# Layer-0 row maxima of the adjacency matrix: computed per block inside the attention phase instead of all up front in the projection phase

A Trainium2 kernel in raw Bass, reviewed for correctness before it was run.

## The reference

~~~python
import numpy as np
import jax
import jax.numpy as jnp
def _softmax(x, axis=-1):
    return jax.nn.softmax(x, axis=axis)
def _gelu(x):
    return jax.nn.gelu(x, approximate=True)
def _silu(x):
    return jax.nn.silu(x)
def _sigmoid(x):
    return jax.nn.sigmoid(x)
def _layernorm(x, axis=-1, eps=1e-5):
    m = jnp.mean(x, axis=axis, keepdims=True)
    v = jnp.var(x, axis=axis, keepdims=True)
    return (x - m) / jnp.sqrt(v + eps)
def _scatter_add(tgt, idx, src, axis=0):
    return tgt.at[idx].add(src)
def _segment_sum(src, seg, n):
    return jax.ops.segment_sum(src, seg, n)
kernel_name = 'mk_adj_preln_d2_adj_512_b33270'
def setup_inputs(seed: int = 0):
    np.random.seed(seed)
    _w = jnp.asarray
    def _rec_inputs():
        import jax
        import jax.numpy as jnp
        _gk = jax.random.key(seed)
        x = -0.0005207 + 1.001 * jax.random.normal(jax.random.fold_in(_gk, 1), (4096, 512), jnp.float32)
        _a = jax.random.bernoulli(jax.random.fold_in(_gk, 2), 0.00195312, (4096, 4096))
        _a = jnp.logical_or(_a, jnp.swapaxes(_a, -1, -2))
        _a = jnp.logical_or(_a, jnp.eye(4096, dtype=bool))
        _af = _a.astype(jnp.float32)
        _af = _af * jax.random.uniform(jax.random.fold_in(_gk, 3), (4096, 4096), jnp.float32, 0.05, 1e+09)
        adj = _af
        return x, adj
    x, adj = _rec_inputs()
    def _L0_gnn_setup():
        import jax, jax.numpy as jnp
        import numpy as np
        N, IN_DIM, H, D = (4096, 512, 8, 64)
        NEG = -1000000000.0
        key = jax.random.key(seed)
        k1, k2, k3, k4, k5, k6 = jax.random.split(key, 6)
        data = jax.random.normal(k1, (N, IN_DIM), dtype=jnp.float32)
        r = jax.random.uniform(k2, (N, N), dtype=jnp.float32)
        connectivity = jnp.where(r < 0.05, 0.0, NEG).astype(jnp.float32)
        lim_w = float(np.sqrt(6.0 / (IN_DIM + H * D)))
        W = jax.random.uniform(k3, (H * D, IN_DIM), jnp.float32, -lim_w, lim_w)
        b = jnp.zeros((H * D,), jnp.float32)
        lim_p = float(np.sqrt(6.0 / (H * D + 1)))
        src_proj = jax.random.uniform(k4, (1, H, D), jnp.float32, -lim_p, lim_p)
        trg_proj = jax.random.uniform(k5, (1, H, D), jnp.float32, -lim_p, lim_p)
        return {'data': data, 'connectivity': connectivity, 'W': W, 'b': b, 'src_proj': src_proj, 'trg_proj': trg_proj}
    _L0_gnn_all = _L0_gnn_setup()
    _L0_gnn_in = {k: v for k, v in _L0_gnn_all.items() if k in ('W', 'b', 'src_proj', 'trg_proj', )}
    del _L0_gnn_all
    def _L1_gnn_setup():
        import jax, jax.numpy as jnp
        import numpy as np
        N = 4096
        INPUT_DIM = 512
        KEY_DIM = 64
        OUT_DIM = 512
        N_HEADS = 8
        def _xavier_normal(key, shape, gain):
            fan_in, fan_out = (shape[-2], shape[-1])
            std = gain * (2.0 / (fan_in + fan_out)) ** 0.5
            return jax.random.normal(key, shape, dtype=jnp.float32) * std
        key = jax.random.key(seed)
        kx, ka, kk, kq, kv, ko = jax.random.split(key, 6)
        gain = 2.0 ** 0.5
        node_matrix = jax.random.normal(kx, (N, INPUT_DIM), dtype=jnp.float32)
        adjacency_matrix = jax.random.randint(ka, (N, N), 0, 2).astype(jnp.float32)
        Wks = _xavier_normal(kk, (N_HEADS, INPUT_DIM, KEY_DIM), gain)
        Wqs = _xavier_normal(kq, (N_HEADS, INPUT_DIM, KEY_DIM), gain)
        Wvs = _xavier_normal(kv, (N_HEADS, INPUT_DIM, KEY_DIM), gain)
        Wo = _xavier_normal(ko, (N_HEADS, KEY_DIM, OUT_DIM), gain)
        return {'node_matrix': node_matrix, 'adjacency_matrix': adjacency_matrix, 'Wks': Wks, 'Wqs': Wqs, 'Wvs': Wvs, 'Wo': Wo}
    _L1_gnn_all = _L1_gnn_setup()
    _L1_gnn_in = {k: v for k, v in _L1_gnn_all.items() if k in ('Wks', 'Wqs', 'Wvs', 'Wo', )}
    del _L1_gnn_all
    return {
        "x": x,
        "adj": adj,
        "L0_gnn_W": _L0_gnn_in["W"],
        "L0_gnn_b": _L0_gnn_in["b"],
        "L0_gnn_src_proj": _L0_gnn_in["src_proj"],
        "L0_gnn_trg_proj": _L0_gnn_in["trg_proj"],
        "L1_gnn_Wks": _L1_gnn_in["Wks"],
        "L1_gnn_Wqs": _L1_gnn_in["Wqs"],
        "L1_gnn_Wvs": _L1_gnn_in["Wvs"],
        "L1_gnn_Wo": _L1_gnn_in["Wo"],
    }
def reference(x, adj, L0_gnn_W, L0_gnn_b, L0_gnn_src_proj, L0_gnn_trg_proj, L1_gnn_Wks, L1_gnn_Wqs, L1_gnn_Wvs, L1_gnn_Wo):
    import jax
    import jax.numpy as jnp
    def _L0_gnn_ref(data, connectivity, W, b, src_proj, trg_proj):
        import jax, jax.numpy as jnp
        import numpy as np
        N, IN_DIM, H, D = (4096, 512, 8, 64)
        NEG = -1000000000.0
        data1 = (data @ W.T + b).reshape(N, H, D)
        src = jnp.einsum('nhd,xhd->nh', data1, src_proj)
        trg = jnp.einsum('nhd,xhd->nh', data1, trg_proj)
        e = src.T[:, :, None] + trg.T[:, None, :]
        e = jnp.where(e >= 0, e, 0.01 * e)
        e = e + connectivity[None, :, :]
        scores = jax.nn.softmax(e, axis=-1)
        out = jnp.einsum('hnm,hmd->hnd', scores, data1.transpose(1, 0, 2))
        out = out.transpose(1, 0, 2).reshape(N, H * D)
        return out
    def _L1_gnn_ref(node_matrix, adjacency_matrix, Wks, Wqs, Wvs, Wo):
        import jax, jax.numpy as jnp
        import numpy as np
        N = 4096
        INPUT_DIM = 512
        KEY_DIM = 64
        OUT_DIM = 512
        N_HEADS = 8
        def _xavier_normal(key, shape, gain):
            fan_in, fan_out = (shape[-2], shape[-1])
            std = gain * (2.0 / (fan_in + fan_out)) ** 0.5
            return jax.random.normal(key, shape, dtype=jnp.float32) * std
        n = adjacency_matrix.shape[0]
        adj = jnp.maximum(adjacency_matrix, jnp.eye(n, dtype=adjacency_matrix.dtype))
        keys = jnp.einsum('nj,hjk->hnk', node_matrix, Wks)
        queries = jnp.einsum('nj,hjk->hnk', node_matrix, Wqs)
        values = jnp.einsum('nj,hjk->hnk', node_matrix, Wvs)
        key_dim = Wks.shape[-1]
        atts = jnp.einsum('hqk,hmk->hqm', queries, keys) / key_dim ** 0.5
        atts = atts - 1e+16 * (1.0 - adj)[None, :, :]
        atts = jax.nn.softmax(atts, axis=-1)
        return jnp.einsum('hqm,hmk,hko->qo', atts, values, Wo)
    h = jnp.maximum(_layernorm(x, axis=-1), 0.0)
    x = x + _L0_gnn_ref(h, adj, L0_gnn_W, L0_gnn_b, L0_gnn_src_proj, L0_gnn_trg_proj)
    h = jnp.maximum(_layernorm(x, axis=-1), 0.0)
    x = x + _L1_gnn_ref(h, adj, L1_gnn_Wks, L1_gnn_Wqs, L1_gnn_Wvs, L1_gnn_Wo)
    return x
_drawn_inputs = setup_inputs
def setup_inputs(seed=0):
    import zlib
    import numpy as np
    out = dict(_drawn_inputs(seed))
    spreads = {'L0_gnn_b': (0.0, 0.1)}
    factors = {}
    for name, (base, spread) in spreads.items():
        noise = np.random.default_rng([zlib.crc32(name.encode()), seed]).standard_normal(out[name].shape)
        drawn = base * np.exp(spread * noise) if base else spread * noise
        out[name] = jnp.asarray(drawn.astype(out[name].dtype))
    for name, factor in factors.items():
        out[name] = (out[name] * factor).astype(out[name].dtype)
    return out
~~~

## The kernel before

This version passed the check below.

Parts that the change does not touch are left out, as marked.

~~~python
import math
from contextlib import ExitStack
import concourse.bass as bass
from concourse import mybir
F32 = mybir.dt.float32
F16 = mybir.dt.float16
BF16 = mybir.dt.bfloat16
ALU = mybir.AluOpType
ACT = mybir.ActivationFunctionType
AX = mybir.AxisListType
P = 128
N = 4096
F = 512
H = 8
D = 64
HP = H // 2
NT = N // P
KC = F // P
QB = 512
NB = N // QB
SUB = QB // P
EPS = 1e-5
G_RING = 8
P_RING = 8
DEN = 32
QUAD = P // DEN
QK_SCALE = 256.0
W_SCALE = 256.0
H_SCALE = 16.0
TERMS = ((0, 0), (0, 1), (1, 0))
C_ROW = 4096.0
CREDIT = 2 * HP * NT
T_FLOOR = -70.0
VK = 2 * D + 2
VL = D + 2
def wait_apart(eng, sem, value, passed):
    eng.wait_ge(sem, value)
    eng.sem_inc(passed, 1)
def layer0_project(nc, T, DR):
    with ExitStack() as ctx:
        def sb(name, shape, dt=F32):
            return ctx.enter_context(nc.sbuf_tensor(name, shape, dt))
        def pb(name, shape, dt=F32):
            return ctx.enter_context(nc.psum_tensor(name, shape, dt))
        def sem(name):
            return ctx.enter_context(nc.semaphore("a_" + name))
        rows = [sb(f"a_rows{s}", [P, N]) for s in range(SUB)]
        xg = sb("a_xg", [P, SUB, F])
        h = sb("a_h", [P, SUB, F])
# ... lines 50 to 58 left out
        bp = sb("a_bp", [2 * H, 1])
        stats = sb("a_stats", [P, SUB, 6])
        mv = sb("a_mv", [P, SUB, 2])
        std = sb("a_std", [P, SUB])
        rstd = sb("a_rstd", [P, SUB])
        nmr = sb("a_nmr", [P, SUB])
        eps = sb("a_eps", [P, 1])
        st = sb("a_st", [2 * H, QB])
        r_sb = sb("a_r", [H, QB])
        am_row = sb("a_am_row", [NT, P])
        tc = sb("a_tc", [P, SUB, H])
        tz = sb("a_tz", [P, SUB, H])
        w = sb("a_w", [P, SUB, H])
        tp = [pb(f"a_tp{i}", [P, QB]) for i in range(2)]
        vp = [pb(f"a_vp{i}", [P, F]) for i in range(SUB)]
        stp = pb("a_stp", [2 * H, QB])
        small = pb("a_small", [P, 3, P])
        tq = small[:, 0, 0:SUB * 2 * H].rearrange("p (s k) -> p s k", s=SUB)
        setup, amp = small[:, 1, 0:KC * 2 * H], small[0:NT, 2, :]
        s_passed = sem("waits_passed")
        s_w = sem("w_in")
        s_row = [sem(f"row_in{s}") for s in range(SUB)]
        s_x = [sem(f"x_in{s}") for s in range(SUB)]
        s_rank = sem("row_ranked")
        s_wh = sem("weights_high")
        s_ws = sem("weights_split")
        s_hTh = sem("hT_high")
        s_tc = sem("t_clamped")
# ... lines 87 to 96 left out
        s_stp = sem("st_psum")
        s_st = sem("st")
        s_tq = sem("t_columns")
        s_wv = sem("wv")
        s_r = sem("r")
        s_rout = sem("r_stored")
        s_vp = sem("v_psum")
        s_v = sem("v_done")
        s_vw = sem("v_weighted")
        s_amp = sem("amax_transposed")
        s_am = sem("amax_row")
        s_amout = sem("amax_stored")
        block = ctx.enter_context(nc.Block())
        @block.sync
        def _(sp):
            sp.dma_start(T["identf"][:, :], DR["identf"]).then_inc(s_w, 16)
            sp.dma_start(T["identb"][:, :], DR["identb"]).then_inc(s_w, 16)
            sp.dma_start(wT[:, :, :], DR["W0T"].rearrange("(c p) n -> p c n", p=P)).then_inc(s_w, 16)
            sp.dma_start(wn[:, :, :], DR["W0"].rearrange("(c p) n -> p c n", p=P)).then_inc(s_w, 16)
            sp.dma_start(pj[:, :, :], DR["proj"].rearrange("(c p) n -> p c n", p=P)).then_inc(s_w, 16)
            sp.dma_start(bcol[:, :], DR["bcol"]).then_inc(s_w, 16)
            sp.dma_start(bias[:, :], DR["b"].partition_broadcast(P)).then_inc(s_w, 16)
            sp.sem_inc(s_rank, SUB)
            with sp.Fori(0, NB) as g:
                for s in range(SUB):
                    sp.wait_ge(s_rank, g * SUB + (s + 1))
                    sp.dma_start(rows[s][:, :], DR["adj"][bass.ds(g * QB + s * P, P), :]).then_inc(s_row[s], 16)
            sp.wait_ge(s_am, 1)
            sp.dma_start(DR["amax"].rearrange("(t p) -> t p", p=P), am_row[:, :]).then_inc(s_amout, 16)
            sp.wait_ge(s_amout, 16)
        def load_x(pool, g):
            for s in range(SUB):
                wait_apart(pool, s_h, g * SUB + (s + 1), s_passed)
                pool.dma_start(xg[:, s, :], DR["x"][bass.ds(g * QB + s * P, P), :]).then_inc(s_x[s], 16)
        def in_blocks(eng, body):
            with eng.Fori(0, NB - 1) as g:
                body(g, False)
            body(NB - 1, True)
        @block.gpsimd
        def _(pool):
            pool.memset(eps[:, :], EPS).then_inc(s_eps, 1)
            pool.sem_inc(s_h, SUB)
            load_x(pool, 0)
            pool.memset(T["V"][:, :, :, D:D + 2], 0.0).then_inc(s_vw, 1)
            def weigh_v(g, s):
                pool.wait_ge(s_v, g * SUB + (s + 1 + SUB))
                rows = T["V"][:, bass.ds(g * SUB + s, 1), :, :].rearrange("p a h k -> p (a h) k")
                nc.gpsimd.tensor_tensor(rows[:, :, 0:D], rows[:, :, 0:D], w[:, s, :].unsqueeze(2).to_broadcast([P, H, D]),
                                        ALU.mult).then_inc(s_vw, 1)
            def body(g, last):
                if not last:
                    load_x(pool, g + 1)
                pool.wait_ge(s_wv, g * 4 + 8)
# ... lines 150 to 153 left out
        def _(dve):
            dve.wait_ge(s_set, 1)
            nc.vector.tensor_copy(wpj[:, :, :], setup.rearrange("p (c k) -> p c k", c=KC)).then_inc(s_setc, 1)
            dve.wait_ge(s_set, 2)
            nc.vector.tensor_copy(bp[:, :], setup[0:2 * H, 0:1]).then_inc(s_setc, 1)
            dve.wait_ge(s_wh, 1)
            nc.vector.scalar_tensor_tensor(out=wS[:, 1, :, :], in0=wT[:, :, :], scalar=W_SCALE, in1=wS[:, 0, :, :],
# ... lines 161 to 167 left out
            def aggregate(g):
                wait_apart(dve, s_chain, g * (SUB + 1) + SUB, s_passed)
                for s in range(SUB):
                    nc.vector.bn_aggr(mv[:, s, :], stats[:, s, :]).then_inc(s_mv, 1)
            def norm(g):
                dve.wait_ge(s_std, g + 1)
                nc.vector.reciprocal(rstd[:, :], std[:, :]).then_inc(s_chain, 1)
                dve.wait_ge(s_chain, g * (SUB + 1) + (SUB + 1))
                nc.vector.scalar_tensor_tensor(out=nmr[:, :], in0=mv[:, :, 0], scalar=-1.0, in1=rstd[:, :],
                                               op0=ALU.mult, op1=ALU.mult).then_inc(s_norm, 1)
            def rank(g, s):
                dve.wait_ge(s_row[s], g * 16 + 16)
                nc.vector.reduce_max(T["amax"][:, bass.ds(g * SUB + s, 1)], rows[s][:, :], AX.X).then_inc(s_rank, 1)
            def store_v(g, s):
                dve.wait_ge(s_vp, g * SUB + (s + 1))
                rows = T["V"][:, bass.ds(g * SUB + s, 1), :, :].rearrange("p a h k -> p (a h) k")
                nc.vector.scalar_tensor_tensor(out=rows[:, :, 0:D], in0=vp[s][:, :].rearrange("p (h k) -> p h k", h=H),
                                               scalar=1.0 / (W_SCALE * H_SCALE),
                                               in1=bias[:, :].rearrange("p (h k) -> p h k", h=H),
                                               op0=ALU.mult, op1=ALU.add).then_inc(s_v, 1)
            def clamp_t(g):
                dve.wait_ge(s_tq, g + 1)
# ... lines 190 to 197 left out
            norm(0)
            def body(g, last):
                for c in range(KC):
                    dve.wait_ge(s_hTh, g * KC + (c + 1))
                    nc.vector.scalar_tensor_tensor(out=hT[:, 1, c, :], in0=tp[c % 2][:, :], scalar=H_SCALE, in1=hT[:, 0, c, :],
                                                   op0=ALU.mult, op1=ALU.subtract).then_inc(s_hT, 1)
                rank(g, 0)
                if not last:
                    for s in range(SUB):
                        bn(g + 1, s)
# ... lines 208 to 210 left out
                clamp_t(g)
                rank(g, 1)
                if not last:
                    norm(g + 1)
                store_v(g, 2)
                store_v(g, 3)
                rank(g, 2)
                rank(g, 3)
            in_blocks(dve, body)
            dve.wait_ge(s_amp, 1)
            nc.vector.tensor_copy(am_row[:, :], amp).then_inc(s_am, 1)
        @block.scalar
        def _(act):
            act.wait_ge(s_w, 16 * 7)
            nc.scalar.activation(wS[:, 0, :, :], wT[:, :, :], ACT.Copy, scale=W_SCALE).then_inc(s_wh, 1)
            act.wait_ge(s_setc, 2)
            nc.scalar.activation(wpjS[:, 0, :, :], wpj[:, :, :], ACT.Copy, scale=W_SCALE).then_inc(s_wh, 1)
            act.wait_ge(s_eps, 1)
            act.sem_inc(s_rout, 16)
            act.sem_inc(s_wv, 4)
            def root(g):
                act.wait_ge(s_mv, g * SUB + SUB)
# ... lines 233 to 239 left out
            relu(0)
            def body(g, last):
                for c in range(KC):
                    act.wait_ge(s_tp, g * KC + (c + 1))
# ... lines 244 to 250 left out
                act.wait_ge(s_r, g + 1)
                act.dma_start(DR["r"][:, bass.ds(g * QB, QB)], r_sb[:, :]).then_inc(s_rout, 16)
                act.wait_ge(s_tc, g * 2 + 2)
                nc.scalar.activation(T["u"][:, bass.ds(g * SUB, SUB), :], tc[:, :, :], ACT.Exp, scale=-0.99).then_inc(s_wv, 1)
                act.wait_ge(s_vw, g * SUB + 1)
                nc.scalar.activation(w[:, :, :], tz[:, :, :], ACT.Exp, scale=0.99).then_inc(s_wv, 1)
# ... lines 257 to 266 left out
        def _(pe):
# ... lines 268 to 280 left out
            pe.wait_ge(s_ws, 2)
            def body(g, last):
                for c in range(KC):
                    if c == 0:
                        pe.wait_ge(s_h, g * SUB + 2 * SUB)
                    pe.wait_ge(s_hT, g * KC + (c + 1))
                    for s in range(SUB):
                        mm = nc.tensor.transpose(tp[c % 2][:, s * P:(s + 1) * P], h[:, s, c * P:(c + 1) * P],
                                                 T["identf"][:, :])
                    mm.then_inc(s_tp, 1)
                pe.wait_ge(s_hT, g * KC + KC + 2)
                for c in range(KC):
                    for i, j in TERMS:
                        mm = nc.tensor.matmul(stp[:, :], wpjS[:, i, c, :], hT[:, j, c, :],
                                              start=(c == 0 and i == j == 0), stop=(c == KC - 1 and i == 1))
                mm.then_inc(s_stp, 1)
                for s in range(SUB):
                    pe.wait_ge(s_v, g * SUB + (s + 1))
                    for c in range(KC):
                        for i, j in TERMS:
                            mm = nc.tensor.matmul(vp[s][:, :], hT[:, i, c, s * P:(s + 1) * P], wS[:, j, c, :],
                                                  start=(c == 0 and i == j == 0), stop=(c == KC - 1 and i == 1))
                    mm.then_inc(s_vp, 1)
                    if s == 1:
                        wait_apart(pe, s_st, g + 1, s_passed)
                        for u in range(SUB):
                            mm = nc.tensor.transpose(tq[:, u, :], st[:, u * P:(u + 1) * P], T["identf"][0:2 * H, 0:2 * H])
                        mm.then_inc(s_tq, 1)
            in_blocks(pe, body)
            pe.wait_ge(s_rank, SUB + NT)
            nc.tensor.transpose(amp, T["amax"][:, :], T["identf"][:, :]).then_inc(s_amp, 1)
def layer0_attention(nc, T, DR):
    PAIR = 2
    LOADS = NT // PAIR
    STAGES = 4
    A_RING = 2
    P_STEPS = 2
    LIFTED = 1
    HV = H - LIFTED
    SHIFT_AHEAD = 3
    BANKS = HP + 1
    COPY_STEP, STORE_LOAD = 1, 9
    TURN_STEPS = (3, 5, 7, 9, 11)
    FIN_LAG = 2
    with ExitStack() as ctx:
        def sb(name, shape, dt=F32):
            return ctx.enter_context(nc.sbuf_tensor(name, shape, dt))
        def pb(name, shape, dt=F32):
            return ctx.enter_context(nc.psum_tensor(name, shape, dt))
        def sem(name):
            return ctx.enter_context(nc.semaphore("b_" + name))
        R = sb("b_R", [P, 2, H, QB])
        am = sb("b_am", [P, 2, QB])
        stage = sb("b_stage", [P, STAGES, PAIR, QB])
        PT = sb("b_P", [P, P_STEPS, H, QB])
        AS = sb("b_AS", [P, P_STEPS, QB])
        G = sb("b_G", [P, P_STEPS, LIFTED, QB])
        nu = sb("b_nu", [P, NT, LIFTED])
        oT = sb("b_oT", [P, BANKS, QB])
        rden = sb("b_rden", [P, SUB, HP, 2])
        o = sb("b_o", [P, 2, SUB, P])
        xg = sb("b_xg", [P, SUB, F])
        acc = [pb(f"b_acc{i}", [P, QB]) for i in range(HP)]
        den = pb("b_den", [P, QB])
        A = [pb(f"b_A{i}", [P, QB]) for i in range(A_RING)]
        turned = pb("b_turned", [P, QB])
        banks = [*acc, den]
        s_passed = sem("waits_passed")
        s_zero = sem("den_zeroed")
        s_am = [sem(f"amax_in{i}") for i in range(2)]
        s_R = [sem(f"r_in{i}") for i in range(2)]
        s_stage = [sem(f"adj_in{i}") for i in range(STAGES)]
        s_sub = sem("adj_shifted")
        s_exp = sem("adj_exp")
        s_expS = sem("adj_exp_sbuf")
# ... lines 356 to 358 left out
        s_P = sem("p_by_vector")
        s_Pp = sem("p_by_gpsimd")
        s_used = sem("p_used")
        s_copy = sem("acc_copied")
        s_turn = sem("acc_transposed")
        s_rd = sem("den_inverted")
        s_o = sem("o_scaled")
        s_fin = sem("x1_part_done")
        s_x = sem("x_in")
        s_out = sem("x1_stored")
        block = ctx.enter_context(nc.Block())
        def each_block(eng, body):
            body(0, 0, 0, True, False)
            with eng.Fori(0, NB // 2 - 1) as i:
                body(i * 2 + 1, i, 1, False, False)
                body(i * 2 + 2, i + 1, 0, False, False)
            body(NB - 1, NB // 2 - 1, 1, False, True)
        @block.sync
        def _(sp):
            def load_r(nb, par):
                sp.dma_start(am[:, par, :], DR["amax"][bass.ds(nb * QB, QB)].partition_broadcast(P)).then_inc(s_am[par], 16)
                for h in range(H):
                    sp.dma_start(R[:, par, h, :], DR["r"][h, bass.ds(nb * QB, QB)].partition_broadcast(P)).then_inc(s_R[par], 16)
            def load_a(nb, k):
                src = DR["adjT"][k * PAIR * P:(k + 1) * PAIR * P, bass.ds(nb * QB, QB)]
                sp.dma_start(stage[:, k % STAGES, :, :], src.rearrange("(m p) n -> p m n", p=P)).then_inc(s_stage[k % STAGES], 16)
            def store(nb):
                wait_apart(sp, s_fin, nb * HP + 2 * HP, s_passed)
                sp.dma_start(DR["x1"][bass.ds(nb * QB, QB), :].rearrange("(s p) f -> p s f", p=P), xg[:, :, :]).then_inc(s_out, 16)
                wait_apart(sp, s_out, nb * 16 + 16, s_passed)
            load_r(0, 0)
            def body(nb, half, par, first, last):
                for k in range(LOADS):
                    if not (first and k < STAGES):
                        wait_apart(sp, s_exp, nb * NT + (PAIR * (k - STAGES) + PAIR), s_passed)
                        wait_apart(sp, s_expS, nb * NT + (PAIR * (k - STAGES) + PAIR), s_passed)
                    load_a(nb, k)
                    if k == STAGES and not last:
                        if not first:
                            wait_apart(sp, s_sub, nb * NT, s_passed)
                            wait_apart(sp, s_P, nb * (NT * HV), s_passed)
                            wait_apart(sp, s_gap, nb * (NT * LIFTED), s_passed)
                        load_r(nb + 1, 1 - par)
                    if k == STORE_LOAD:
                        if not first:
                            store(nb - 1)
                        sp.dma_start(xg[:, :, :], DR["x"][bass.ds(nb * QB, QB), :].rearrange("(s p) f -> p s f", p=P)).then_inc(s_x, 16)
            each_block(sp, body)
            store(NB - 1)
        @block.gpsimd
        def _(pool):
            pool.sem_inc(s_fin, HP)
            def shift_adj(nb, half, par, m):
                if m == 0:
                    pool.wait_ge(s_am[par], half * 16 + 16)
                if m % PAIR == 0:
                    k = m // PAIR
                    pool.wait_ge(s_stage[k % STAGES], nb * (16 * LOADS // STAGES) + 16 * (k // STAGES + 1))
                tile = stage[:, m // PAIR % STAGES, m % PAIR, :]
                nc.gpsimd.tensor_tensor(tile, tile, am[:, par, :], ALU.subtract).then_inc(s_sub, 1)
            def add_o(nb, hp):
                if hp == 0:
# ... lines 421 to 424 left out
            def mask_lifted(nb, m, first):
# ... lines 426 to 428 left out
                for i in range(LIFTED):
                    pool.wait_ge(s_G, nb * (NT * LIFTED) + (m * LIFTED + i + 1))
                    nc.gpsimd.tensor_tensor(PT[:, m % P_STEPS, HV + i, :], G[:, m % P_STEPS, i, :], AS[:, m % P_STEPS, :],
                                            ALU.mult).then_inc(s_Pp, 1)
            def body(nb, half, par, first, last):
                for m in range(NT):
                    if m == 0:
# ... lines 436 to 446 left out
        def _(act):
            act.wait_ge(s_nu, 1)
            def exp_adj(nb, m, first):
                act.wait_ge(s_sub, nb * NT + (m + 1))
                if not (first and m < A_RING):
                    act.wait_ge(s_P, nb * (NT * HV) + (m - A_RING + 1) * HV)
# ... lines 453 to 467 left out
            def copy_acc(nb, b):
# ... lines 469 to 471 left out
                nc.scalar.activation(oT[:, b, :], banks[b][:, :], ACT.Copy).then_inc(s_copy, 1)
            def body(nb, half, par, first, last):
                for m in range(NT):
                    exp_adj(nb, m, first)
# ... lines 476 to 483 left out
        def _(dve):
            nc.vector.memset(den[:, :], 0.0).then_inc(s_zero, 1)
            dve.sem_inc(s_o, 1)
            nc.vector.tensor_scalar(nu[:, :, :], T["u"][:, :, HV:H], -1.0, None, ALU.mult).then_inc(s_nu, 1)
            def finish(nb, b):
                dve.wait_ge(s_turn, nb * BANKS + (b + 1 + BANKS))
                if b == 0:
                    view = turned[:, :].rearrange("p (s i j) -> p s i j", s=SUB, i=HP)
                    nc.vector.reciprocal(rden[:, :, :, :], view[:, :, :, 0:2]).then_inc(s_rd, 1)
                    return
                hp = b - 1
                dve.wait_ge(s_fin, nb * HP + (hp + 3))
                dve.wait_ge(s_rd, nb + 1)
                nc.vector.tensor_tensor(o[:, hp % 2, :, :].rearrange("p s (x d) -> p s x d", x=2),
                                        turned[:, :].rearrange("p (s x d) -> p s x d", s=SUB, x=2),
                                        rden[:, :, hp, :].unsqueeze(3).to_broadcast([P, SUB, 2, D]), ALU.mult).then_inc(s_o, 1)
            def body(nb, half, par, first, last):
                for m in range(NT):
                    if m == 0:
                        dve.wait_ge(s_R[par], half * (16 * H) + 16 * H)
                    dve.wait_ge(s_exp, nb * NT + (m + 1))
                    if not (first and m < P_STEPS):
                        dve.wait_ge(s_used, nb * NT + (m - P_STEPS + 1))
                    for h in range(HV):
                        nc.vector.scalar_tensor_tensor(out=PT[:, m % P_STEPS, h, :], in0=R[:, par, h, :],
                                                       scalar=T["u"][:, m, h:h + 1], in1=A[m % A_RING][:, :],
                                                       op0=ALU.max, op1=ALU.mult).then_inc(s_P, 1)
                    if not first and m - FIN_LAG in TURN_STEPS:
                        finish(nb - 1, TURN_STEPS.index(m - FIN_LAG))
            each_block(dve, body)
            for b in range(BANKS):
                finish(NB - 1, b)
        @block.tensor
        def _(pe):
            pe.wait_ge(s_zero, 1)
            pe.sem_inc(s_turn, BANKS)
            def turn(nb, b):
                pe.wait_ge(s_copy, nb * BANKS + BANKS)
# ... lines 522 to 525 left out
                for s in range(SUB):
                    mm = nc.tensor.transpose(turned[:, s * P:(s + 1) * P], oT[:, (b - 1) % BANKS, s * P:(s + 1) * P], T["identf"][:, :])
                mm.then_inc(s_turn, 1)
            def body(nb, half, par, first, last):
                for m in range(NT):
                    for h in range(H):
# ... lines 532 to 554 left out
def layer1_project(nc, T, DR):
    RING = 4
    UNSCALE = QK_SCALE / (W_SCALE * H_SCALE)
    PAIRS = 2 * HP
    with ExitStack() as ctx:
        def sb(name, shape, dt=F32):
            return ctx.enter_context(nc.sbuf_tensor(name, shape, dt))
        def pb(name, shape, dt=F32):
            return ctx.enter_context(nc.psum_tensor(name, shape, dt))
        def sem(name):
            return ctx.enter_context(nc.semaphore("c_" + name))
# ... lines 566 to 568 left out
        W = [sb(f"c_w{x}", [P, KC, F]) for x in "qkv"]
        WS = [sb(f"c_w{x}S", [P, 2, KC, F], F16) for x in "qkv"]
# ... lines 571 to 581 left out
        vp = [pb(f"c_vp{i}", [P, F]) for i in range(2)]
        s_passed = sem("waits_passed")
        s_w = sem("w_in")
        s_x = [sem(f"x_in{s}") for s in range(SUB)]
# ... lines 586 to 607 left out
        def _(sp):
# ... lines 609 to 613 left out
            with sp.Fori(0, NB) as g:
                for j in range(PAIRS):
                    sp.wait_ge(s_lo, g * PAIRS + (j + 1))
                    row, i, to = (j % HP) * P, j % RING, "qk"[j // HP]
                    for half, tile in (("h", hi), ("l", lo)):
                        sp.dma_start(DR[to + half][row:row + P, bass.ds(g * QB, QB)], tile[:, i, :]).then_inc(s_qout[i], 16)
                for s in range(SUB):
                    sp.wait_ge(s_v, g * SUB + (s + 3))
# ... lines 622 to 625 left out
            sp.wait_ge(s_vout, 16 * SUB * (NB + 1))
        def in_blocks(eng, body):
            with eng.Fori(0, NB - 1) as g:
                body(g, False)
            body(NB - 1, True)
        @block.gpsimd
        def _(pool):
# ... lines 633 to 637 left out
            with pool.Fori(0, NB) as g:
                for s in range(SUB):
                    wait_apart(pool, s_h, g * SUB + (s + 1), s_passed)
                    pool.dma_start(xg[:, s, :], DR["x1"][bass.ds(g * QB + s * P, P), :]).then_inc(s_x[s], 16)
        @block.vector
        def _(dve):
# ... lines 644 to 646 left out
            def aggregate(g):
                wait_apart(dve, s_chain, g * (SUB + 1) + SUB, s_passed)
                for s in range(SUB):
                    nc.vector.bn_aggr(mv[:, s, :], stats[:, s, :]).then_inc(s_mv, 1)
# ... lines 651 to 660 left out
            for i in range(3):
                dve.wait_ge(s_wh, i + 1)
                nc.vector.scalar_tensor_tensor(out=WS[i][:, 1, :, :], in0=W[i][:, :, :], scalar=W_SCALE, in1=WS[i][:, 0, :, :],
                                               op0=ALU.mult, op1=ALU.subtract).then_inc(s_ws, 1)
            def body(g, last):
                for c in range(KC):
                    dve.wait_ge(s_hTh, g * KC + (c + 1))
# ... lines 668 to 686 left out
        def _(act):
# ... lines 688 to 701 left out
            for s in range(SUB):
                relu(0, s)
            def body(g, last):
                for c in range(KC):
                    act.wait_ge(s_tp, g * KC + (c + 1))
# ... lines 707 to 722 left out
        def _(pe):
            pe.wait_ge(s_ws, 3)
            pe.sem_inc(s_hT, KC)
            pe.sem_inc(s_v, 2)
            def body(g, last):
                pe.wait_ge(s_h, g * SUB + 2 * SUB)
                for c in range(KC):
# ... lines 730 to 753 left out
def layer1_attention(nc, T, DR):
    TILES = 2 * HP * NT
    PAIR = 2 * NT
    STEPS = HP * NT
    LAG = 2
    F_RING, H_RING = 4, 8
    H_STEPS = H_RING // 2
    GROUPS = 4
    PER = NT // GROUPS
    MC = N // QB
    GUARDS = 2 * SUB * MC
    CW = 1024
    CH = N // CW
    CHUNKS = SUB * CH
    M1_USES = HP + SUB
    ROW_OPS = CH + 2
    MASK_OPS = 1 + SUB * ROW_OPS
    FIRST_G, LAST_G = 5, 29
    MT_STEP = 10
    K = D + 1
    COPY_STEP, NORM_STEP, TURN_STEP, BACK_STEP, WO_STEP, STORE_STEP = LAG, 3, 5, 7, 11, 28
    EXP_SCALE = 1.0 / (QK_SCALE * QK_SCALE * D ** 0.5)
    P_SHIFT = math.log(4096.0) / EXP_SCALE
    MASK_FLOOR = -32768.0 / EXP_SCALE
# ... lines 778 to 792 left out
    AHEAD = NT - MT_STEP
# ... lines 794 to 815 left out
    FIRST_C, LAST_C = (HP - 2) * NT + 20, (HP - 1) * NT + 5
    CHUNK_STEPS = [*range(FIRST_C, FIRST_C + CHUNKS - CH), *range(LAST_C, LAST_C + CH)]
    POOL_SLOTS = (0, 1, 2, 3)
    PER_RING = (F_RING - len(POOL_SLOTS), len(POOL_SLOTS))
    SPLITS = tuple(n * TILES // F_RING for n in PER_RING)
# ... lines 821 to 824 left out
    with ExitStack() as ctx:
        def sb(name, shape, dt=F32):
            return ctx.enter_context(nc.sbuf_tensor(name, shape, dt))
        def pb(name, shape, dt=F32):
            return ctx.enter_context(nc.psum_tensor(name, shape, dt))
        def sem(name):
            return ctx.enter_context(nc.semaphore("d_" + name))
        KA = sb("d_KA", [P, 2, 2, N], F16)
        KB = sb("d_KB", [P, 2, N], F16)
        V = sb("d_V", [P, NT, 2, VK], F16)
        QA = sb("d_QA", [P, 2, 2, QB], F16)
        QL = sb("d_QL", [P, 2, 2, QB], F16)
        MR = sb("d_MR", [P, SUB, N], BF16)
        MT = sb("d_MT", [P, NT, QB], BF16)
# ... lines 839 to 841 left out
        PF = sb("d_PF", [P, F_RING, QB])
        PH = sb("d_PH", [P, H_RING, QB], F16)
        PL = sb("d_PL", [P, H_RING, QB], F16)
# ... lines 845 to 861 left out
        misc0h = misc0[:, :].bitcast(BF16)
        s_passed = sem("waits_passed")
        s_const = sem("const_in")
        s_set = sem("constants_set")
# ... lines 866 to 898 left out
        def load_q(sp, par, hp, nb):
            for x in range(2):
                row = (2 * hp + x) * D
                for half in range(2):
                    sp.dma_start(QA[half * D:(half + 1) * D, par, x, :], DR["qh"][row:row + D, bass.ds(nb * QB, QB)]).then_inc(s_Q[par], 16)
                sp.dma_start(QL[0:D, par, x, :], DR["ql"][row:row + D, bass.ds(nb * QB, QB)]).then_inc(s_Q[par], 16)
        def load_kb(sp, hp, i):
            cols = slice(i * PER * P, (i + 1) * PER * P)
# ... lines 907 to 909 left out
        def load_v(sp, hp, i):
            rows = slice(i * PER * P, (i + 1) * PER * P)
            sp.dma_start(V[:, i * PER:(i + 1) * PER, :, :].rearrange("p m a n -> p m (a n)"),
                         DR["v1"][hp, rows, :].rearrange("(m p) k -> p m k", p=P)).then_inc(s_V[i], 16)
        def load_diagonals(sp, nb):
            for s in range(SUB):
                rows = bass.ds(nb * QB + s * P, P)
                sp.dma_start(dblk[:, s, :], DR["adj"][rows, bass.ds(nb * QB + s * P, P)]).then_inc(s_dblk, 16)
        def load_chunk(sp, nb, ci):
            s, c = divmod(ci, CH)
            sp.dma_start(stage[:, ci % 2, :], DR["adj"][bass.ds(nb * QB + s * P, P), c * CW:(c + 1) * CW]).then_inc(s_stage[ci % 2], 16)
        def chunk_done(ci):
            return 1 + ROW_OPS * (ci // CH) + ci % CH + 1
        @block.sync
        def _(sp):
# ... lines 925 to 931 left out
            for ci in range(2, CHUNKS):
                sp.wait_ge(s_mk, chunk_done(ci - 2))
                load_chunk(sp, 0, ci)
            for i in range(GROUPS):
                load_kb(sp, 0, i)
                load_v(sp, 0, i)
            def store(nb):
                wait_apart(sp, s_m1, nb * M1_USES + (M1_USES + 1), s_passed)
                sp.dma_start(DR["out"][bass.ds(nb * QB, QB), :].rearrange("(s p) f -> p s f", p=P), xr[:, :, :]).then_inc(s_out, 16)
                wait_apart(sp, s_out, nb * 16 + 16, s_passed)
            def body(nb, first):
                for hp in range(HP):
                    nxt, par = (hp + 1) % HP, (hp + 1) % 2
                    for mb in range(NT):
                        step = hp * NT + mb
                        if mb == 0:
                            wait_apart(sp, s_S, nb * TILES + (hp * PAIR + CREDIT), s_passed)
                            load_q(sp, par, nxt, nb if hp < HP - 1 else (nb + 1) % NB)
                            load_ka(sp, par, nxt)
# ... lines 951 to 958 left out
                        if step == FIRST_C - 3:
                            wait_apart(sp, s_mk, nb * MASK_OPS + MASK_OPS, s_passed)
                            load_diagonals(sp, (nb + 1) % NB)
                            chunks = range(2)
                        else:
                            chunks = [CHUNK_STEPS.index(step) + 2] if step in CHUNK_STEPS[:CHUNKS - 2] else []
                        for ci in chunks:
                            done = chunk_done(ci - 2) if ci >= 2 else chunk_done(CHUNKS + ci - 2) - MASK_OPS
                            wait_apart(sp, s_mk, nb * MASK_OPS + (MASK_OPS + done), s_passed)
                            load_chunk(sp, (nb + 1) % NB, ci)
                        if step == STORE_STEP:
                            if not first:
                                store(nb - 1)
                            sp.dma_start(xr[:, :, :], DR["x1"][bass.ds(nb * QB, QB), :].rearrange("(s p) f -> p s f", p=P)).then_inc(s_x, 16)
            body(0, True)
            with sp.Fori(0, NB - 1) as i:
# ... lines 975 to 980 left out
            for i in range(GROUPS):
                sp.wait_ge(s_KB[i], 32 * (HP * NB + 1))
                sp.wait_ge(s_V[i], 16 * (HP * NB + (1 if i < GROUPS - 1 else 0)))
        def split(eng, engine, nb, t):
            engine.wait_ge(s_P, nb * TILES + (CREDIT + t + 1))
            eng.tensor_tensor(PL[:, t % H_RING, :], PF[:, t % F_RING, :], PH[:, t % H_RING, :],
# ... lines 987 to 1041 left out
        def _(dve):
# ... lines 1043 to 1053 left out
            def mask_setup(nb):
                nc.vector.tensor_scalar(brow[:, :], T["amax"][:, bass.ds(nb * SUB, SUB)], 1.0, None,
                                        ALU.max).then_inc(s_mk, 1)
            def mask_chunk(run, nb, ci):
                s, c = divmod(ci, CH)
                at = run * MASK_OPS + chunk_done(ci)
                dve.wait_ge(s_stage[ci % 2], run * (16 * CHUNKS // 2) + 16 * (ci // 2 + 1))
                dve.wait_ge(s_mk, at - 1)
                nc.vector.tensor_scalar(MR[:, s, c * CW:(c + 1) * CW], stage[:, ci % 2, :], brow[:, s:s + 1], MASK_FLOOR,
# ... lines 1063 to 1065 left out
                dve.wait_ge(s_dblk, run * (16 * SUB) + 16 * SUB)
                nc.vector.tensor_tensor(dblk[:, s, :], dblk[:, s, :], T["identf"][:, :], ALU.max).then_inc(s_mk, 1)
                dve.wait_ge(s_mk, at + 1)
                nc.vector.tensor_scalar(MR[:, s, bass.ds(nb * QB + s * P, P)], dblk[:, s, :], brow[:, s:s + 1], MASK_FLOOR,
                                        ALU.is_lt, ALU.mult).then_inc(s_mk, 1)
            def guard(it, gi, mask_count=None):
# ... lines 1072 to 1074 left out
                if gi >= 2 or not isinstance(it, int):
                    dve.wait_ge(s_gm, it * GUARDS + (gi - 1))
                wait_apart(dve, s_G, it * GUARDS + (gi + 1), s_passed)
                nc.vector.tensor_tensor_reduce(out=junk[:, gi % 2, :], in0=gd[gi % 2][:, :], in1=MR[:, s, c * QB:(c + 1) * QB],
                                               scale=1.0, scalar=-3.0e38, op0=ALU.add, op1=ALU.max,
                                               accum_out=gm[:, s, c:c + 1]).then_inc(s_gm, 1)
                if c == MC - 1 and s == SUB - 1:
                    dve.wait_ge(s_gm, it * GUARDS + (gi + 1))
                    nc.vector.reduce_max(cm[:, :], gm[:, :, :], AX.X).then_inc(s_cm, 1)
                    dve.wait_ge(s_cm, it * 2 + (x + 1))
                    if not (isinstance(it, int) and it == 0 and x == 0):
# ... lines 1086 to 1159 left out
        def _(pe):
# ... lines 1161 to 1165 left out
            def guard(it, par, gi, count):
# ... lines 1167 to 1173 left out
                nc.tensor.matmul(gd[gi % 2][:, :], QA[:, par, x, s * P:(s + 1) * P], KA[:, par, x, c * QB:(c + 1) * QB],
                                 start=True, stop=True).then_inc(s_G, 1)
            def crow(it, x, uses):
                pe.wait_ge(s_cmh, it * 2 + (x + 1))
# ... lines 1178 to 1188 left out
            def scores(nb, hp, mb, x):
# ... lines 1190 to 1193 left out
                nc.tensor.matmul(bank, KB[:, x, mb * P:(mb + 1) * P], QL[:, par, x, :], start=False, stop=False)
                nc.tensor.matmul(bank, T["identb"][:, :], MT[:, mb, :], start=False, stop=True).then_inc(s_S, 1)
            def products(nb, step):
                hp, mb = divmod(step, NT)
# ... lines 1198 to 1298 left out
def build(nc, DR):
    with ExitStack() as ctx:
        def sb(name, shape, dt=F32):
            return ctx.enter_context(nc.sbuf_tensor(name, shape, dt))
        T = {
# ... lines 1304 to 1306 left out
        with ExitStack() as layer0:
            def sb0(name, shape, dt=F32):
                return layer0.enter_context(nc.sbuf_tensor(name, shape, dt))
# ... lines 1310 to 1315 left out
_SCRATCH = [("amax", (N,), F32), ("r", (H, N), F32), ("x1", (N, F), F32), ("v1", (HP, N, 2 * VK), F16),
            ("qh", (F, N), F16), ("ql", (F, N), F16), ("kh", (F, N), F16), ("kl", (F, N), F16)]
def kernel(**inputs):
# ... lines 1319 to 1336 left out
    DR = {k[3:]: nc.dram_tensor(k, v.shape, mybir.dt.from_np(v.dtype), kind="ExternalInput").ap() for k, v in arrays.items()}
    DR |= {k: nc.dram_tensor(f"scratch_{k}", shape, dt, kind="Internal").ap() for k, shape, dt in _SCRATCH}
    DR["out"] = nc.dram_tensor("out_dram", (N, F), F32, kind="ExternalOutput").ap()
# ... lines 1340 to 1342 left out
~~~

## The change

The projection phase used to stream all 4096 adjacency rows through SBUF only to take row maxima. It now ranks just the first block of 512 rows and writes those maxima straight to DRAM, without the PE transpose. The attention phase ranks block nb+1 while it works on block nb: the sync engine loads sixteen 1024-column chunks into a four-slot ring, VectorE reduces each chunk, and a final reduce fills four columns of `T["amax"]`. Those columns are stored to DRAM and broadcast back as the next block's shift row, so the adjacency traffic and the reductions overlap with attention work.

~~~diff
--- before.py
+++ after.py
@@ -64,18 +64,17 @@
         nmr = sb("a_nmr", [P, SUB])
         eps = sb("a_eps", [P, 1])
         st = sb("a_st", [2 * H, QB])
         r_sb = sb("a_r", [H, QB])
-        am_row = sb("a_am_row", [NT, P])
         tc = sb("a_tc", [P, SUB, H])
         tz = sb("a_tz", [P, SUB, H])
         w = sb("a_w", [P, SUB, H])
         tp = [pb(f"a_tp{i}", [P, QB]) for i in range(2)]
         vp = [pb(f"a_vp{i}", [P, F]) for i in range(SUB)]
         stp = pb("a_stp", [2 * H, QB])
-        small = pb("a_small", [P, 3, P])
+        small = pb("a_small", [P, 2, P])
         tq = small[:, 0, 0:SUB * 2 * H].rearrange("p (s k) -> p s k", s=SUB)
-        setup, amp = small[:, 1, 0:KC * 2 * H], small[0:NT, 2, :]
+        setup = small[:, 1, 0:KC * 2 * H]
         s_passed = sem("waits_passed")
         s_w = sem("w_in")
         s_row = [sem(f"row_in{s}") for s in range(SUB)]
         s_x = [sem(f"x_in{s}") for s in range(SUB)]
@@ -102,10 +101,8 @@
         s_rout = sem("r_stored")
         s_vp = sem("v_psum")
         s_v = sem("v_done")
         s_vw = sem("v_weighted")
-        s_amp = sem("amax_transposed")
-        s_am = sem("amax_row")
         s_amout = sem("amax_stored")
         block = ctx.enter_context(nc.Block())
         @block.sync
         def _(sp):
@@ -115,23 +112,22 @@
             sp.dma_start(wn[:, :, :], DR["W0"].rearrange("(c p) n -> p c n", p=P)).then_inc(s_w, 16)
             sp.dma_start(pj[:, :, :], DR["proj"].rearrange("(c p) n -> p c n", p=P)).then_inc(s_w, 16)
             sp.dma_start(bcol[:, :], DR["bcol"]).then_inc(s_w, 16)
             sp.dma_start(bias[:, :], DR["b"].partition_broadcast(P)).then_inc(s_w, 16)
-            sp.sem_inc(s_rank, SUB)
-            with sp.Fori(0, NB) as g:
-                for s in range(SUB):
-                    sp.wait_ge(s_rank, g * SUB + (s + 1))
-                    sp.dma_start(rows[s][:, :], DR["adj"][bass.ds(g * QB + s * P, P), :]).then_inc(s_row[s], 16)
-            sp.wait_ge(s_am, 1)
-            sp.dma_start(DR["amax"].rearrange("(t p) -> t p", p=P), am_row[:, :]).then_inc(s_amout, 16)
+            for s in range(SUB):
+                sp.dma_start(rows[s][:, :], DR["adj"][s * P:(s + 1) * P, :]).then_inc(s_row[s], 16)
+            sp.wait_ge(s_rank, SUB)
+            sp.dma_start(DR["amax"][0:QB].rearrange("(t p) -> p t", p=P), T["amax"][:, 0:SUB],
+                         allow_slow_non_contiguous=True).then_inc(s_amout, 16)
             sp.wait_ge(s_amout, 16)
         def load_x(pool, g):
             for s in range(SUB):
                 wait_apart(pool, s_h, g * SUB + (s + 1), s_passed)
                 pool.dma_start(xg[:, s, :], DR["x"][bass.ds(g * QB + s * P, P), :]).then_inc(s_x[s], 16)
         def in_blocks(eng, body):
-            with eng.Fori(0, NB - 1) as g:
-                body(g, False)
+            body(0, False)
+            with eng.Fori(0, NB - 2) as i:
+                body(i + 1, False)
             body(NB - 1, True)
         @block.gpsimd
         def _(pool):
             pool.memset(eps[:, :], EPS).then_inc(s_eps, 1)
@@ -175,10 +171,11 @@
                 dve.wait_ge(s_chain, g * (SUB + 1) + (SUB + 1))
                 nc.vector.scalar_tensor_tensor(out=nmr[:, :], in0=mv[:, :, 0], scalar=-1.0, in1=rstd[:, :],
                                                op0=ALU.mult, op1=ALU.mult).then_inc(s_norm, 1)
             def rank(g, s):
-                dve.wait_ge(s_row[s], g * 16 + 16)
-                nc.vector.reduce_max(T["amax"][:, bass.ds(g * SUB + s, 1)], rows[s][:, :], AX.X).then_inc(s_rank, 1)
+                if isinstance(g, int) and g == 0:
+                    dve.wait_ge(s_row[s], 16)
+                    nc.vector.reduce_max(T["amax"][:, s:s + 1], rows[s][:, :], AX.X).then_inc(s_rank, 1)
             def store_v(g, s):
                 dve.wait_ge(s_vp, g * SUB + (s + 1))
                 rows = T["V"][:, bass.ds(g * SUB + s, 1), :, :].rearrange("p a h k -> p (a h) k")
                 nc.vector.scalar_tensor_tensor(out=rows[:, :, 0:D], in0=vp[s][:, :].rearrange("p (h k) -> p h k", h=H),
@@ -216,10 +213,8 @@
                 store_v(g, 3)
                 rank(g, 2)
                 rank(g, 3)
             in_blocks(dve, body)
-            dve.wait_ge(s_amp, 1)
-            nc.vector.tensor_copy(am_row[:, :], amp).then_inc(s_am, 1)
         @block.scalar
         def _(act):
             act.wait_ge(s_w, 16 * 7)
             nc.scalar.activation(wS[:, 0, :, :], wT[:, :, :], ACT.Copy, scale=W_SCALE).then_inc(s_wh, 1)
@@ -306,10 +301,8 @@
                         for u in range(SUB):
                             mm = nc.tensor.transpose(tq[:, u, :], st[:, u * P:(u + 1) * P], T["identf"][0:2 * H, 0:2 * H])
                         mm.then_inc(s_tq, 1)
             in_blocks(pe, body)
-            pe.wait_ge(s_rank, SUB + NT)
-            nc.tensor.transpose(amp, T["amax"][:, :], T["identf"][:, :]).then_inc(s_amp, 1)
 def layer0_attention(nc, T, DR):
     PAIR = 2
     LOADS = NT // PAIR
     STAGES = 4
@@ -319,8 +312,12 @@
     HV = H - LIFTED
     SHIFT_AHEAD = 3
     BANKS = HP + 1
     COPY_STEP, STORE_LOAD = 1, 9
+    CW = N // 4
+    CHUNKS = SUB * N // CW
+    ROW_RING = 4
+    FIRST_RANK, FIRST_LOAD, AMAX_LOAD = 4, 10, 14
     TURN_STEPS = (3, 5, 7, 9, 11)
     FIN_LAG = 2
     with ExitStack() as ctx:
         def sb(name, shape, dt=F32):
@@ -339,8 +336,10 @@
         oT = sb("b_oT", [P, BANKS, QB])
         rden = sb("b_rden", [P, SUB, HP, 2])
         o = sb("b_o", [P, 2, SUB, P])
         xg = sb("b_xg", [P, SUB, F])
+        rows = sb("b_rows", [P, ROW_RING, CW])
+        part = sb("b_part", [P, SUB, N // CW])
         acc = [pb(f"b_acc{i}", [P, QB]) for i in range(HP)]
         den = pb("b_den", [P, QB])
         A = [pb(f"b_A{i}", [P, QB]) for i in range(A_RING)]
         turned = pb("b_turned", [P, QB])
@@ -364,8 +363,12 @@
         s_rd = sem("den_inverted")
         s_o = sem("o_scaled")
         s_fin = sem("x1_part_done")
         s_x = sem("x_in")
+        s_row = [sem(f"row_in{i}") for i in range(ROW_RING)]
+        s_rank = sem("chunk_ranked")
+        s_amax = sem("rows_ranked")
+        s_amout = sem("amax_stored")
         s_out = sem("x1_stored")
         block = ctx.enter_context(nc.Block())
         def each_block(eng, body):
             body(0, 0, 0, True, False)
@@ -374,10 +377,21 @@
                 body(i * 2 + 2, i + 1, 0, False, False)
             body(NB - 1, NB // 2 - 1, 1, False, True)
         @block.sync
         def _(sp):
+            def load_am(nb, par):
+                sp.dma_start(am[:, par, :], DR["amax"][bass.ds(nb * QB, QB)].partition_broadcast(P)).then_inc(s_am[par], 16)
+            def load_rows(nb, ci):
+                s, c = divmod(ci, N // CW)
+                src = DR["adj"][bass.ds(nb * QB + s * P, P), c * CW:(c + 1) * CW]
+                sp.dma_start(rows[:, ci % ROW_RING, :], src).then_inc(s_row[ci % ROW_RING], 16)
+            def store_amax(nb):
+                wait_apart(sp, s_amax, nb + 1, s_passed)
+                sp.dma_start(DR["amax"][bass.ds(nb * QB + QB, QB)].rearrange("(t p) -> p t", p=P),
+                             T["amax"][:, bass.ds(nb * SUB + SUB, SUB)],
+                             allow_slow_non_contiguous=True).then_inc(s_amout, 16)
+                wait_apart(sp, s_amout, nb * 16 + 16, s_passed)
             def load_r(nb, par):
-                sp.dma_start(am[:, par, :], DR["amax"][bass.ds(nb * QB, QB)].partition_broadcast(P)).then_inc(s_am[par], 16)
                 for h in range(H):
                     sp.dma_start(R[:, par, h, :], DR["r"][h, bass.ds(nb * QB, QB)].partition_broadcast(P)).then_inc(s_R[par], 16)
             def load_a(nb, k):
                 src = DR["adjT"][k * PAIR * P:(k + 1) * PAIR * P, bass.ds(nb * QB, QB)]
@@ -385,8 +399,9 @@
             def store(nb):
                 wait_apart(sp, s_fin, nb * HP + 2 * HP, s_passed)
                 sp.dma_start(DR["x1"][bass.ds(nb * QB, QB), :].rearrange("(s p) f -> p s f", p=P), xg[:, :, :]).then_inc(s_out, 16)
                 wait_apart(sp, s_out, nb * 16 + 16, s_passed)
+            load_am(0, 0)
             load_r(0, 0)
             def body(nb, half, par, first, last):
                 for k in range(LOADS):
                     if not (first and k < STAGES):
@@ -394,12 +409,21 @@
                         wait_apart(sp, s_expS, nb * NT + (PAIR * (k - STAGES) + PAIR), s_passed)
                     load_a(nb, k)
                     if k == STAGES and not last:
                         if not first:
-                            wait_apart(sp, s_sub, nb * NT, s_passed)
                             wait_apart(sp, s_P, nb * (NT * HV), s_passed)
                             wait_apart(sp, s_gap, nb * (NT * LIFTED), s_passed)
                         load_r(nb + 1, 1 - par)
+                    for ci in range(2 * k - FIRST_LOAD, 2 * k - FIRST_LOAD + 2):
+                        if not last and 0 <= ci < CHUNKS:
+                            if not (first and ci < ROW_RING):
+                                wait_apart(sp, s_rank, nb * CHUNKS + (ci - ROW_RING + 1), s_passed)
+                            load_rows(nb + 1, ci)
+                    if k == AMAX_LOAD and not last:
+                        store_amax(nb)
+                        if not first:
+                            wait_apart(sp, s_sub, nb * NT, s_passed)
+                        load_am(nb + 1, 1 - par)
                     if k == STORE_LOAD:
                         if not first:
                             store(nb - 1)
                         sp.dma_start(xg[:, :, :], DR["x"][bass.ds(nb * QB, QB), :].rearrange("(s p) f -> p s f", p=P)).then_inc(s_x, 16)
@@ -496,8 +520,15 @@
                 dve.wait_ge(s_rd, nb + 1)
                 nc.vector.tensor_tensor(o[:, hp % 2, :, :].rearrange("p s (x d) -> p s x d", x=2),
                                         turned[:, :].rearrange("p (s x d) -> p s x d", s=SUB, x=2),
                                         rden[:, :, hp, :].unsqueeze(3).to_broadcast([P, SUB, 2, D]), ALU.mult).then_inc(s_o, 1)
+            def rank_chunk(nb, ci):
+                s, c = divmod(ci, N // CW)
+                dve.wait_ge(s_row[ci % ROW_RING], nb * (16 * CHUNKS // ROW_RING) + 16 * (ci // ROW_RING + 1))
+                nc.vector.reduce_max(part[:, s, c:c + 1], rows[:, ci % ROW_RING, :], AX.X).then_inc(s_rank, 1)
+                if ci == CHUNKS - 1:
+                    dve.wait_ge(s_rank, nb * CHUNKS + CHUNKS)
+                    nc.vector.reduce_max(T["amax"][:, bass.ds(nb * SUB + SUB, SUB)], part[:, :, :], AX.X).then_inc(s_amax, 1)
             def body(nb, half, par, first, last):
                 for m in range(NT):
                     if m == 0:
                         dve.wait_ge(s_R[par], half * (16 * H) + 16 * H)
@@ -507,8 +538,10 @@
                     for h in range(HV):
                         nc.vector.scalar_tensor_tensor(out=PT[:, m % P_STEPS, h, :], in0=R[:, par, h, :],
                                                        scalar=T["u"][:, m, h:h + 1], in1=A[m % A_RING][:, :],
                                                        op0=ALU.max, op1=ALU.mult).then_inc(s_P, 1)
+                    if not last and FIRST_RANK <= m < FIRST_RANK + CHUNKS:
+                        rank_chunk(nb, m - FIRST_RANK)
                     if not first and m - FIN_LAG in TURN_STEPS:
                         finish(nb - 1, TURN_STEPS.index(m - FIN_LAG))
             each_block(dve, body)
             for b in range(BANKS):
~~~

## The check

The check is the build for the chip, then a run in the instruction-level simulator with its race detector on. The run must end, and the outputs must be finite and agree with the reference within bounds. The ways it can end:

A. it passes
B. a data race: two accesses to the same memory (SBUF, PSUM or DRAM) that nothing orders, a PSUM bank conflict among them
C. a semaphore race: a wait that different increments can meet, or an increment or clear that is not ordered with a wait and can change what the wait sees
D. deadlock or hang: instructions wait on each other for ever, whether the build finds the cycle, the simulator stops, or the run times out
E. NaN or inf turns up in an output or on the way
F. wrong values: finite, but they differ from the reference by more than the check allows
G. a read of memory that was never written or still holds another tile's data, or an access out of bounds
H. the build refuses the kernel: no space, an operand or instruction that the hardware rules do not allow, or a check of the builder such as low-precision accumulation
I. the chip stops the program with an error

## The review, before the run

**Deadlock (highest risk).** VectorE now waits on loads that the sync engine issues between its own blocking waits.
- Chunk ci is loaded at k = 5 + ci//2 and ranked at m = ci + 4. The load at k waits for `s_exp` at 2k-6, so exp(2k-7), which needs the products of step 2k-9. VectorE issues those before it needs chunks 2k-10 and 2k-9, at m = 2k-6 and 2k-5.
- Ring reuse needs chunk ci-4 ranked, at m = ci, four steps earlier.
- The tight place is `store(nb - 1)` at k = 9, which waits for every `add_o` of the previous block. The last `finish` is at VectorE m = 13, after `rank_chunk` of chunk 9. Chunks 8 and 9 are issued at k = 9 before the `STORE_LOAD` branch, so `finish` can run.
- VectorE then blocks at m = 14 on chunk 10, with the products of step 14 already issued. GpSimd can therefore reach step 16, since exp(16) needs only the products of step 14. The `add_o` schedule is not shown. The old version already had to finish `add_o` around the point where `shift_adj(20)` needs load k = 10, normally step 16 or earlier. This place deserves the least trust, but it closes.
- At k = 14, `store_amax` waits for VectorE m = 19. Chunk 15 was loaded at k = 12.

**Counts.**
- Projection: the `s_rank` credit is gone. Four ranks run in the peeled `body(0, False)`, and the sync engine waits for `SUB`. Later trips have g as an expression or 7, so they skip the rank. `Fori(0, NB - 2)` with `i + 1` covers blocks 1 to 6, and block 7 follows.
- `s_row[i]` gains 4·16 = 64 per block, matching `16 * CHUNKS // ROW_RING`.
- `s_rank` gains 16 per block. The non-first wait for ci = 0 is 16nb-3, which is chunk 12 of the previous block and slot 0.
- `s_amax` and `s_amout` advance once per block for nb = 0..6.

**Races.**
- `rows`: the read follows `s_row`, and the overwrite follows `s_rank`. Each row semaphore has one load in flight.
- `part`: the final reduce waits for `nb * CHUNKS + CHUNKS`. The next block's writes follow row loads issued after the sync engine passed `s_amax`, so that reuse is ordered too.
- DRAM `amax`: `load_am` is issued only after the `s_amout` wait. Block 0 is stored and awaited before the projection block ends.
- `am`: the slot's old reader is covered by `wait_apart(sp, s_sub, nb * NT, s_passed)`, moved together with the load. GpSimd still waits on `s_am[par]`.
- `R`: its readers are still covered by `s_P` and `s_gap`. Dropping `s_sub` there loses nothing.

**Layout and initialisation.** Row t·128+p sits at `T["amax"][p, t]`, and "(t p) -> p t" writes it to the same DRAM index. The project phase fills columns 0–3 and attention fills 4–31, so layer 1's `brow` reads only written columns. The final reduce maps [P,4,4] to [P,4] along X. The largest dynamic slice is nb = 6: rows 3584–4095 and columns 28–31.

**Space.** Attention's SBUF tensors were about 114 KiB. `rows` adds 16 KiB, and the persistent tensors are about 68 KiB if V is fp32. The total is near 198 KiB, below the roughly 208 KiB that the Trainium skill's SBUF page calls usable. PSUM stays at eight banks in attention and in projection.

**Build.** `store_amax` uses a register offset on both the SBUF and the DRAM side, and a 4-byte strided destination with `allow_slow_non_contiguous=True`. It needs 512 element descriptors, far below the per-engine limit on the skill's DMA page. Both features are new in this file, so a refusal is the main remaining chance.

**Numerics.** A maximum of chunk maxima is exact, so the shift and the layer-1 mask are unchanged.

Chances: A 83%, B 3%, C 2%, D 4%, E 1%, F 1%, G 1%, H 4%, I 1%.

Forecast: A.

## The result

The version passed the check. It also gave the right result on a Trainium2 chip.

## An earlier try

An earlier version of this change deadlocked:

~~~text
DeadlockException: Deadlock detected!
simulate(): machine quiescent with 52 timeline(s) still parked — deadlock:
  core 0 I-1993: parked on SemWait { wait: SyncWait { sync_type: semaphore, id: 144, ant_name: Some("b_adj_in3"), wait_mode: sem_ge_imm, wait_value: Some(16), wait_reg: None }, receive_overhead_ns: 35 }
  core 0 I-1996: parked on DeviceAcquire { device: Engine { engine: Pool, component: WAIT_STAGE }, role: OTHER, parts: DeviceParts { mask: 65535, mode: 0 } }
  core 0 I-2965: parked on SemWait { wait: SyncWait { sync_type: semaphore, id: 152, ant_name: Some("b_p_by_gpsimd"), wait_mode: sem_ge_imm, wait_value: Some(4), wait_reg: None }, receive_overhead_ns: 8 }
  core 0 I-2966: parked on DeviceAcquire { device: Engine { engine: Activation, component: WAIT_STAGE }, role: OTHER, parts: DeviceParts { mask: 65535, mode: 0 } }
  core 0 I-2968: parked on DeviceAcquire { device: Engine { engine: Activation, component: WAIT_STAGE }, role: OTHER, parts: DeviceParts { mask: 65535, mode: 0 } }
  core 0 I-2970: parked on DeviceAcquire { device: Engine { engine: Activation, component: WAIT_STAGE }, role: OTHER, parts: DeviceParts { mask: 65535, mode: 0 } }
[cut]
~~~

From that version to this one:

~~~diff
--- before.py
+++ after.py
@@ -310,19 +310,19 @@
     P_STEPS = 2
     LIFTED = 1
     HV = H - LIFTED
     SHIFT_AHEAD = 3
     BANKS = HP + 1
     COPY_STEP, STORE_LOAD = 1, 9
     CW = N // 4
     CHUNKS = SUB * N // CW
     ROW_RING = 4
-    FIRST_RANK, AMAX_LOAD = 4, 13
+    FIRST_RANK, FIRST_LOAD, AMAX_LOAD = 4, 10, 14
     TURN_STEPS = (3, 5, 7, 9, 11)
     FIN_LAG = 2
     with ExitStack() as ctx:
         def sb(name, shape, dt=F32):
             return ctx.enter_context(nc.sbuf_tensor(name, shape, dt))
         def pb(name, shape, dt=F32):
             return ctx.enter_context(nc.psum_tensor(name, shape, dt))
         def sem(name):
             return ctx.enter_context(nc.semaphore("b_" + name))
@@ -407,20 +407,20 @@
                     if not (first and k < STAGES):
                         wait_apart(sp, s_exp, nb * NT + (PAIR * (k - STAGES) + PAIR), s_passed)
                         wait_apart(sp, s_expS, nb * NT + (PAIR * (k - STAGES) + PAIR), s_passed)
                     load_a(nb, k)
                     if k == STAGES and not last:
                         if not first:
                             wait_apart(sp, s_P, nb * (NT * HV), s_passed)
                             wait_apart(sp, s_gap, nb * (NT * LIFTED), s_passed)
                         load_r(nb + 1, 1 - par)
-                    for ci in range(2 * k, 2 * k + 2):
-                        if not last and ci < CHUNKS:
+                    for ci in range(2 * k - FIRST_LOAD, 2 * k - FIRST_LOAD + 2):
+                        if not last and 0 <= ci < CHUNKS:
                             if not (first and ci < ROW_RING):
                                 wait_apart(sp, s_rank, nb * CHUNKS + (ci - ROW_RING + 1), s_passed)
                             load_rows(nb + 1, ci)
                     if k == AMAX_LOAD and not last:
                         store_amax(nb)
                         if not first:
                             wait_apart(sp, s_sub, nb * NT, s_passed)
                         load_am(nb + 1, 1 - par)
                     if k == STORE_LOAD:
~~~

## Why

**What decided it: the row loads against the sync engine's own adjacency loads.** The earlier try loaded chunks 2k and 2k+1 at load k, and it deadlocked. The cycle can be counted in block 0 at k = 2.

- The sync engine has issued `load_a(nb, 2)`. For chunk 5 it must pass `wait_apart(sp, s_rank, nb * CHUNKS + (ci - ROW_RING + 1), s_passed)` with value 2, and `load_a(nb, 3)` comes after that in its order.
- The second `s_rank` increment is `rank_chunk` of chunk 1, at VectorE m = 5. It lies behind `dve.wait_ge(s_used, nb * NT + (m - P_STEPS + 1))`, value 4, so PE must have finished step 3.
- PE's step 3 uses all H heads, and the last one comes from GpSimd's fourth `s_Pp` increment.
- The log shows a wait on `b_adj_in3` for 16. In `shift_adj` that is load k = 3, tile m = 6. It also shows a wait on `b_p_by_gpsimd` for 4. GpSimd therefore stood at shift 6 with its fourth mask not done, which fits `SHIFT_AHEAD = 3`.

So the sync engine waited for VectorE, VectorE for PE, PE for GpSimd, and GpSimd for the load behind the sync engine's wait. The printed log is cut and does not name the engine that waits on `b_p_by_gpsimd` (the entries after it are Activation's, so it may be ScalarE), so the sync, VectorE and PE legs come from the code.

In general the try waited at load k for VectorE step 2k+1. That step needs mask 2k-1, which is behind shift 2k+2, which needs load k+1.

**The new offset.** With `FIRST_LOAD = 10`, load k brings chunks 2k-10 and 2k-9. The stricter ring wait is for chunk 2k-13, ranked at m = 2k-9. That needs mask 2k-11, behind shift 2k-8, hence load k-4, already issued. The older `s_exp` wait at the same k already covers exp(2k-7), which needs the products of step 2k-9, so the ring wait adds almost nothing.

The opposite direction also closes. VectorE needs chunk 2j at m = 2j+4, loaded at k = 5+j. The sync engine gets there once both exponentials have passed step 2j+3. Those need products of step 2j+1 and masks up to about 2j+1, all before VectorE's wait.

**The store at k = 9.** Chunks 8 and 9 are issued before the `STORE_LOAD` branch. `store(nb - 1)` needs the last `finish`, at m = 13, which stands after the ranks of chunks 8 (m = 12) and 9 (m = 13). Had the branch stood before the chunk loop, the store would have waited on ranks whose loads were behind it (not run).

**The maxima.** `store_amax` at k = 14 waits for VectorE m = 19; chunk 15 was loaded at k = 12. `load_am` follows the full `s_amout` wait, and the next block's adjacency loads follow `load_am`. The `am` slot's last readers are covered by `wait_apart(sp, s_sub, nb * NT, s_passed)`, which moved together with the load.

**Same-engine order.** The final reduce reads `part` behind `dve.wait_ge(s_rank, nb * CHUNKS + CHUNKS)`. The Trainium skill's VectorE page says the pipeline drain does not make a same-engine read-after-write safe, so this wait is needed. The next block's writes to `part` follow row loads issued after the `s_amax` wait.

**Projection.** `rank` runs only for an integer g of 0, so the peeled `body(0, False)` supplies the four increments of `sp.wait_ge(s_rank, SUB)`. With the old `Fori(0, NB - 1)` no rank would have run and that wait would never have been met (not run).

**Not settled.** GpSimd's step order, including the place of `add_o`, is in lines left out; the pass shows it is compatible. The move of `AMAX_LOAD` from 13 to 14 came in the same edit. By the counts 13 would also have closed, so it does not look like the cure; not run alone. No timing is shown.

## On a chip

The amax stores write single 4-byte elements to DRAM, and the skill's DMA page says transfers under 512 B are done as read-modify-write; it does not say whether neighbouring small writes of one DMA could disturb each other. The simulator pass alone leaves that open, and the reported right result on a Trainium2 chip is the only evidence shown for it.

## The review in hindsight

The forecast was right. The deciding step was the schedule count, "Chunk ci is loaded at k = 5 + ci//2 and ranked at m = ci + 4", followed by placing chunks 8 and 9 before the store at k = 9.

One step was thin. "Ring reuse needs chunk ci-4 ranked, at m = ci, four steps earlier" measures the gap on VectorE's clock. What matters is which adjacency load stands behind that wait on the sync engine, and whether VectorE's step m = ci can be reached without it. The same sentence about four steps would fit the earlier try, which deadlocked on this kind of wait. Following `s_used` back through PE and GpSimd's mask to a shift three tiles ahead would have closed it with numbers: load k-4 in this version.

The review put its least trust in the k = 9 store instead, where the order was sound.

## What to carry to other kernels

When a new blocking wait goes into an engine that also feeds others, list what stands behind that wait in its code order, then trace the awaited event back through every engine to see whether it needs any of that. Count run-ahead: an engine that works three tiles ahead holds up its current tile when the load for the later one is missing. A ring whose reuse wait is safe at one load offset can deadlock at another, so work the offset out in steps of both engines.
